# A change to a kernel

A Trainium2 kernel in Tile. Each change is traced through the code before it is run; then its result is given, and at the end why.

## The inputs

From the reference program:

~~~python
kernel_name = 'mk_sandwich_d1_jaxref_r8_993c89'
~~~

The reference program's inputs, by name, type and shape:

~~~text
L0_attn_hidden_states: float32 [32, 256, 128]
L0_attn_encoder_hidden_states: float32 [1, 256, 128]
L0_attn_scorer_logits: float32 [1, 256]
L0_attn_ln1_g: float32 [128]
L0_attn_ln1_b: float32 [128]
L0_attn_c_attn_w: float32 [128, 384]
L0_attn_c_attn_b: float32 [384]
L0_attn_attn_proj_w: float32 [128, 128]
L0_attn_attn_proj_b: float32 [128]
L0_attn_lnx_g: float32 [128]
L0_attn_lnx_b: float32 [128]
L0_attn_q_attn_w: float32 [128, 128]
L0_attn_q_attn_b: float32 [128]
L0_attn_x_kv_w: float32 [128, 256]
L0_attn_x_kv_b: float32 [256]
L0_attn_x_proj_w: float32 [128, 128]
L0_attn_x_proj_b: float32 [128]
L0_attn_ln2_g: float32 [128]
L0_attn_ln2_b: float32 [128]
L0_attn_fc_w: float32 [128, 512]
L0_attn_fc_b: float32 [512]
L0_attn_mlp_proj_w: float32 [512, 128]
L0_attn_mlp_proj_b: float32 [128]
L0_ffn_gate_w: float32 [128, 8]
L0_ffn_gate_b: float32 [8]
L0_ffn_sw1: float32 [1, 128, 256]
L0_ffn_sb1: float32 [1, 256]
L0_ffn_sw2: float32 [1, 128, 128]
L0_ffn_sb2: float32 [1, 128]
L0_ffn_rw1: float32 [8, 128, 256]
L0_ffn_rb1: float32 [8, 256]
L0_ffn_rw2: float32 [8, 128, 128]
L0_ffn_rb2: float32 [8, 128]
~~~

## The kernel

This version passes the check below. Parts that the changes do not touch are left out, as marked.

~~~python
from contextlib import ExitStack
import concourse.bass as bass
import concourse.tile as tile
from concourse import mybir
from concourse._compat import with_exitstack
from concourse.masks import make_identity
F32 = mybir.dt.float32
BF16 = mybir.dt.bfloat16
AF = mybir.ActivationFunctionType
ALU = mybir.AluOpType
AX = mybir.AxisListType
PSUM = bass.MemoryType.PSUM
P = 128
D = 128
S = 256
NH = 16
HD = 8
NG = 4
NJ = 4
FF = 512
NE = 8
EPS = 1e-5
SCALE = HD ** -0.5
NEG = -1e30
LAG = 13
V_BUFS = 4
QK_BUFS = 4
AHEAD = 7
COLS = ["ln1_g", "ln1_b", "lnx_g", "lnx_b", "ln2_g", "ln2_b", "bq", "bk", "bqx", "bkx", "bv", "bvx"]
C_FC = len(COLS)
C_B1 = C_FC + FF // P
NCOL = C_B1 + 2 * (NE + 1)
R_BO, R_BOX, R_BM, R_SC = 0, D, 2 * D, 3 * D
R_GB = R_SC + S
NROW = R_GB + NE
@with_exitstack
def transformer_moe_kernel(ctx: ExitStack, tc: tile.TileContext, ins, out: bass.AP):
    nc = tc.nc
    x_in = ins["x"]
    NT = x_in.shape[0] // P
    NB = NT // 2
    const = ctx.enter_context(tc.tile_pool(name="const", bufs=1))
    h_all = const.tile([P, NT, D], F32, name="h_all")
    xv = x_in.rearrange("(n p) d -> p n d", p=P)
    cols = const.tile([P, NCOL], F32, name="cols")
    nc.scalar.dma_start(out=cols, in_=ins["cols"])
    rows = const.tile([P, NROW], F32, name="rows")
    def weight(name, shape, src, eng):
        t = const.tile(shape, F32, name=name)
        eng.dma_start(out=t, in_=src)
        return t
# ... lines 52 to 58 left out
    def col(i):
        return cols[:, i : i + 1]
    c_of = {n: col(i) for i, n in enumerate(COLS)}
    def row(at, n):
        return rows[:, at : at + n]
    ident = const.tile([P, P], F32, name="ident")
    make_identity(nc, ident)
    ident_b = const.tile([P, P], BF16, name="ident_b")
    make_identity(nc, ident_b)
    nhalf = const.tile([P, 4], F32, name="nhalf")
    nc.gpsimd.memset(nhalf, -0.5)
    strips = const.tile([P, 9 * P + 2 * 32], BF16, name="strips")
# ... lines 71 to 74 left out
    q_spare = {cross: const.tile([HD, S], BF16, name=f"q_spare{int(cross)}") for cross in (False, True)}
    k_spare = const.tile([HD, 3, S], BF16, name="k_spare")
    parts = const.tile([1, 3, S], BF16, name="parts")
    mod32 = const.tile([P, 3 * NJ], F32, name="mod32")
    div32 = const.tile([P, 4], F32, name="div32")
    pick = const.tile([P, NJ, P], BF16, name="pick")
    def spares():
        for cross, t in q_spare.items():
            nc.gpsimd.memset(t, 0.0)
            nc.gpsimd.affine_select(out=t, in_=t, compare_op=ALU.is_ge, fill=NEG, base=2 * cross,
                                    pattern=[[1, S]], channel_multiplier=-32)
        nc.gpsimd.memset(q_spare[True][0:1], 1.0)
        nc.gpsimd.memset(k_spare, 0.0)
        first = k_spare[:, 0, :]
        nc.gpsimd.memset(first, 1.0)
        nc.gpsimd.affine_select(out=first, in_=first, compare_op=ALU.is_ge, fill=0.0, base=0,
                                pattern=[[1, S]], channel_multiplier=-32)
        nc.gpsimd.affine_select(out=first, in_=first, compare_op=ALU.is_ge, fill=0.0, base=31,
                                pattern=[[-1, S]], channel_multiplier=32)
    def diagonals():
        nc.gpsimd.memset(strips[0:32], 0.0)
        for t, n, base in ((eye, 4, 0), (eye_q[True], 5, -2)):
            nc.gpsimd.affine_select(out=t[0:32], in_=t[0:32], compare_op=ALU.not_equal, fill=1.0, base=base,
                                    pattern=[[32, n], [-1, P]], channel_multiplier=1)
        for t, m in ((tri_q, 1), (tri_k, -1)):
            nc.gpsimd.affine_select(out=t[0:32], in_=t[0:32], compare_op=ALU.is_ge, fill=NEG, base=0,
                                    pattern=[[-m, 32]], channel_multiplier=m)
        for g in range(1, NG):
            nc.sync.dma_start(out=strips[32 * g : 32 * g + 32], in_=strips[0:32])
    def logit_parts():
        left = const.tile([1, S], F32, name="left")
        nc.vector.tensor_scalar(left, rows[0:1, R_SC : R_SC + S], -3e38, None, ALU.max)
        for i in range(3):
            nc.vector.tensor_copy(parts[:, i, :], left)
            if i < 2:
                nc.vector.tensor_tensor(left, left, parts[:, i, :], ALU.subtract)
    def picks():
        nc.vector.tensor_reduce(
            mod32, ident.rearrange("p (t r) -> p r t", r=32)[:, 0 : 3 * NJ, :], AX.X, ALU.add)
        nc.vector.tensor_reduce(div32, ident.rearrange("p (t r) -> p t r", r=32), AX.X, ALU.add)
        pick_j = const.tile([P, NJ], F32, name="pick_j")
        nc.vector.tensor_reduce(pick_j, mod32.rearrange("p (t j) -> p j t", j=NJ), AX.X, ALU.add)
        nc.vector.tensor_copy(pick, pick_j.unsqueeze(2).to_broadcast([P, NJ, P]))
    bqs = const.tile([P, 2], F32, name="bqs")
    nc.vector.tensor_scalar(bqs[:, 0:1], c_of["bq"], SCALE, None, ALU.mult)
    nc.vector.tensor_scalar(bqs[:, 1:2], c_of["bqx"], SCALE, None, ALU.mult)
    ps = ctx.enter_context(tc.tile_pool(name="ps", bufs=8, space=PSUM))
    def bank(name):
        return ps.tile([P, 512], F32, tag="ps", name=name)
    out_bias = {cross: const.tile([P, 1, D], F32, name=f"out_bias{int(cross)}") for cross in (False, True)}
    def out_biases():
        for cross, name, w, at in ((False, "bv", wo, R_BO), (True, "bvx", wox, R_BOX)):
            wide = const.tile([P, P], F32, name=f"{name}_wide")
            nc.vector.tensor_copy(wide, c_of[name].to_broadcast([P, P]))
            pb = bank("pb")
            nc.tensor.matmul(pb[:, 0:D], lhsT=wide, rhs=w, start=True, stop=True)
            nc.vector.tensor_tensor(out_bias[cross][:, 0, :], pb[:, 0:D], row(at, D), ALU.add)
    def moments(pool, srcs, tag):
        n = len(srcs)
        st = pool.tile([P, n, 6], F32, tag=f"st{tag}", name="st")
        mv = pool.tile([P, n, 2], F32, tag=f"mv{tag}", name="mv")
        for i, s in enumerate(srcs):
            nc.vector.bn_stats(st[:, i, :], s)
            nc.vector.bn_aggr(mv[:, i, :], st[:, i, :])
        return mv
    def rsqrt(pool, mv, mul, add, tag):
        n = mv.shape[1]
        r = pool.tile([P, n], F32, tag=f"r{tag}", name="r")
        nc.gpsimd.tensor_scalar(r, mv[:, :, 1], mul, add, ALU.mult, ALU.add)
        nc.gpsimd.tensor_tensor(r, r, nhalf[:, 0:n], ALU.pow)
        return r
    def normed(dst, src, mv, r, i):
        nc.vector.tensor_scalar(dst, src, mv[:, i, 0:1], r[:, i : i + 1], ALU.subtract, ALU.mult)
    with ExitStack() as actx:
        wk = actx.enter_context(tc.tile_pool(name="wk", bufs=3))
        wl = actx.enter_context(tc.tile_pool(name="wl", bufs=5))
        wtp = actx.enter_context(tc.tile_pool(name="wtp", bufs=22))
        kx = actx.enter_context(tc.tile_pool(name="kx", bufs=1))
        dram = actx.enter_context(tc.tile_pool(name="dram", bufs=1, space=bass.MemoryType.DRAM))
        def transposed(srcs, g, b, dst):
            pt = bank("pt_x")
            for i, s in enumerate(srcs):
                nc.tensor.transpose(pt[:, i * P : (i + 1) * P], s, ident)
            n = len(srcs) * P
            if g is None:
                nc.scalar.copy(dst, pt[:, 0:n])
            else:
                nc.scalar.activation(dst, pt[:, 0:n], AF.Identity, bias=b, scale=g)
        def query_rows(name):
            return dram.tile([NJ, 32, 4, S], BF16, name=name)
        def key_rows(name):
            return dram.tile([NJ, 32, 4, 3, S], BF16, name=name)
        q_rows = {cross: [query_rows(f"q{int(cross)}{i}") for i in range(QK_BUFS)] for cross in (False, True)}
        k_rows = [key_rows(f"k{i}") for i in range(QK_BUFS)]
        kx_rows = key_rows("kx")
        def fill_spare(d, src):
            n = len(src.shape) - 1
            if n == 1:
                to = d.rearrange("c (g d) i t -> d (c g) i t", d=HD)[:, :, 3, :]
                nc.sync.dma_start(out=to, in_=src.unsqueeze(1).to_broadcast([HD, NJ * NG, S]))
            else:
                to = d.rearrange("c (g d) i j t -> d (c g) i (j t)", d=HD)[:, :, 3, :]
                nc.sync.dma_start(out=to, in_=src.rearrange("d j t -> d (j t)").unsqueeze(1).to_broadcast([HD, NJ * NG, 3 * S]))
        def projected(*todo):
            n = len(todo)
            pq = bank("pq")
            for i, (w, xT, _, _, _) in enumerate(todo):
                nc.tensor.matmul(pq[:, i * S : i * S + S], lhsT=w, rhs=xT, start=True, stop=True)
            x = wk.tile([P, n, S], F32, tag="qk", name="qk", bufs=2)
            for i, (_, _, bias, scale, _) in enumerate(todo):
                nc.scalar.activation(x[:, i, :], pq[:, i * S : i * S + S], AF.Identity, bias=bias, scale=scale)
            p = wk.tile([P, n, 3, S], BF16, tag="qkp", name="qkp", bufs=2)
            nc.gpsimd.tensor_copy(p[:, :, 0, :], x)
            nc.gpsimd.tensor_tensor(x, x, p[:, :, 0, :], ALU.subtract)
            nc.gpsimd.tensor_copy(p[:, :, 1, :], x)
            nc.gpsimd.tensor_tensor(p[:, :, 2, :], x, p[:, :, 1, :], ALU.subtract)
# ... lines 191 to 197 left out
        def load_queries(t, d):
            nc.sync.dma_start(out=t, in_=d.rearrange("c m i t -> (m i) c t"))
        def load_keys(t, d):
            nc.sync.dma_start(out=t.rearrange("p c j t -> p c (j t)"), in_=d.rearrange("c m i j t -> (m i) c (j t)"))
        qs = {cross: [kx.tile([P, NJ, S], BF16, name=f"qs{int(cross)}{i}") for i in range(QK_BUFS)]
              for cross in (False, True)}
        krs = [kx.tile([P, NJ, 3, S], BF16, name=f"kr{i}") for i in range(QK_BUFS)]
        krx = kx.tile([P, NJ, 3, S], BF16, name="krx")
        WINDOW = (0, 32, 82, 114)
        VW = 164
        def of_heads(t, n):
            return t.rearrange("p s (j x) -> p s j x", x=41)[:, :, :, 0:n]
        def values(w, xT, dst):
            pv = bank("pv")
            for t in range(2):
                nc.tensor.matmul(pv[:, t * D : (t + 1) * D], lhsT=xT[:, t * P : (t + 1) * P], rhs=w,
                                 start=True, stop=True)
            for t in range(2):
                nc.scalar.copy(of_heads(dst[:, t], HD),
                               pv[:, t * D : (t + 1) * D].rearrange("p (s j d) -> p s j d", j=NJ, d=HD))
        v_pads = [kx.tile([P, 2, NG, VW], F32, name=f"vpad{i}") for i in range(V_BUFS)]
        v_cross = kx.tile([P, 2, NG, VW], F32, name="vpadx")
        def value_frame(t):
            nc.vector.memset(t, 0.0)
            for kb in range(2):
                nc.vector.memset(of_heads(t[:, kb], HD + 1)[:, :, :, HD : HD + 1], 1.0)
        mps = {}
        for cross in (False, True):
            for qb in range(2):
                for i in range(2):
                    mps[cross, qb, i] = kx.tile([P, NG, 32], BF16, name=f"mparts{int(cross)}{qb}{i}")
        def max_frames(cross):
            for qb in range(2):
                for i in range(2):
                    nc.gpsimd.memset(mps[cross, qb, i], 0.0)
        encT = kx.tile([P, S], F32, name="encT")
        def encoder_rows():
            fill_spare(kx_rows, k_spare)
            to = kx_rows.rearrange("c (g d) i j t -> d (c g) i (j t)", d=HD)[0:1, :, 3, :]
            nc.sync.dma_start(out=to, in_=parts.rearrange("d j t -> d (j t)").unsqueeze(1).to_broadcast([1, NJ * NG, 3 * S]))
        def encoder_turned():
            transposed([enc[:, 0, :], enc[:, 1, :]], None, None, encT)
        def encoder_keys():
            projected((wkvx[:, 0:D], encT, c_of["bkx"], 1.0, kx_rows))
            load_keys(krx, kx_rows)
        def encoder_values():
            value_frame(v_cross)
            values(wkvx[:, D : 2 * D], encT, v_cross)
        held = {}
        def take(key, x):
            assert key not in held, key
            held[key] = x
        def give(key, x):
            assert held.pop(key) is x
        class Attention:
            def __init__(self, b, cross):
                self.b, self.cross = b, cross
                self.hs = [h_all[:, 2 * b + t, :] for t in range(2)]
                self.ms, self.mp, self.wts, self.avs, self.done = {}, {}, {}, {}, 0
            def load(self):
                self.x = wl.tile([P, 2, D], F32, tag="x", name="x")
                nc.sync.dma_start(out=self.x, in_=xv[:, 2 * self.b : 2 * self.b + 2, :])
            def spares(self):
                i = self.b % QK_BUFS
                fill_spare(q_rows[self.cross][i], q_spare[self.cross])
                if not self.cross:
                    fill_spare(k_rows[i], k_spare)
            def normed_in(self):
                self.xn = wk.tile([P, 2, D], F32, tag="xn", name="xn")
                if self.cross:
                    mv = moments(wk, self.hs, "a")
                    r = rsqrt(wk, mv, 1.0, EPS, "a")
                    for t in range(2):
                        normed(self.xn[:, t, :], self.hs[t], mv, r, t)
                else:
                    xs = [self.x[:, t, :] for t in range(2)]
                    mv = moments(wk, xs, "a")
                    r1 = rsqrt(wk, mv, 1.0, EPS, "a")
                    r2 = rsqrt(wk, mv, 1.0 + EPS, EPS * EPS, "b")
                    for t in range(2):
                        normed(self.xn[:, t, :], xs[t], mv, r2, t)
                        normed(self.hs[t], xs[t], mv, r1, t)
            def biased(self):
                h = h_all[:, 2 * self.b : 2 * self.b + 2, :]
                nc.gpsimd.tensor_tensor(h, h, out_bias[self.cross].to_broadcast([P, 2, D]), ALU.add)
            def turned(self):
                self.xT = wk.tile([P, S], F32, tag="xT", name="xT")
                n = "lnx" if self.cross else "ln1"
                transposed([self.xn[:, 0, :], self.xn[:, 1, :]], c_of[n + "_g"], c_of[n + "_b"], self.xT)
            def projections(self):
                i = self.b % QK_BUFS
                take(("qs", self.cross, i), self)
                self.qs = qs[self.cross][i]
                dq = q_rows[self.cross][i]
                if self.cross:
                    projected((wqx, self.xT, bqs[:, 1:2], SCALE, dq))
                    load_queries(self.qs, dq)
                    self.kr, self.vp = krx, v_cross
                    return
                take(("kr", i), self)
                self.kr = krs[i]
# ... lines 299 to 301 left out
                load_keys(self.kr, k_rows[i])
            def values(self):
                take(("v", self.b % V_BUFS), self)
                self.vp = v_pads[self.b % V_BUFS]
                if self.b < V_BUFS:
                    value_frame(self.vp)
                values(wqkv[:, 2 * D : 3 * D], self.xT, self.vp)
            def query_halves(self):
                out = []
                for qb in range(2):
                    n = 4 if qb == 0 and not self.cross else 2
                    out += [(qb, range(j, j + n), gp) for j in range(0, NJ, n) for gp in range(2)]
                return out
            def maxima(self, qb, js, gp):
                nk = S if qb else (P + 2 if self.cross else P)
                n = len(js)
                if qb not in self.ms:
                    self.ms[qb] = wl.tile([P, NG, NJ], F32, tag="m", name="m")
                m = self.ms[qb]
                work, tiles = {}, []
                for g in (2 * gp, 2 * gp + 1):
                    st = slice(32 * g, 32 * g + 32)
                    t3 = bank("sc")[:, 0 : n * nk].rearrange("p (c k) -> p c k", k=nk)
                    tiles.append((g, t3))
                    todo = [(nk, t3[:, c, :], self.qs[st, j, qb * P : qb * P + P], self.kr[st, j, part, 0:nk],
                             (c, part) == (0, 0)) for c, j in enumerate(js) for part in range(3)]
                    for a in range(5 if self.cross and not qb else 4):
                        k0 = qb * P + 32 * a
                        w = min(32, nk - k0)
                        todo.append((n * w, t3[:, :, k0 : k0 + w], eye_q[self.cross][st, a, :],
                                     tri_q[st, 0:w].unsqueeze(1).to_broadcast([32, n, w]), False))
                    work[g] = todo
                def after():
                    for g, t3 in tiles:
                        nc.vector.tensor_reduce(m[:, g, js[0] : js[0] + n], t3, AX.X, ALU.max, negate=True)
                return work, after
            def split(self, qb):
                m = self.ms[qb]
                mp = self.mp[qb] = mps[self.cross, qb, self.b % 2]
                r = wk.tile([P, NG, NJ], F32, tag="mr", name="mr")
                for i in range(3):
                    p = mp[:, :, NJ * i : NJ * i + NJ]
                    nc.gpsimd.tensor_copy(p, m if i == 0 else r)
                    if i < 2:
                        nc.gpsimd.tensor_tensor(r, m if i == 0 else r, p, ALU.subtract)
            def turned_maxima(self, qb):
                if qb == 0:
                    self.mT = wl.tile([P, S], BF16, tag="mT", name="mT")
                pt = ps.tile([P, P], BF16, tag="ps", name="pt_m")
                nc.tensor.transpose(pt, self.mp[qb].rearrange("p g r -> p (g r)"), ident_b)
                nc.scalar.copy(self.mT[:, qb * P : qb * P + P], pt)
            def key_halves(self):
                out = []
                for kb in range(2):
                    n = 4 if kb and not self.cross else 2
                    out += [(kb, range(j, j + n), gp) for j in range(0, NJ, n) for gp in range(2)]
                return out
            def queries(self, kb):
                q0 = 0 if kb == 0 else (P - 2 if self.cross else P)
                return q0, S - q0
            def weights(self, kb, js, gp):
                q0, nq = self.queries(kb)
                n = len(js)
                work, tiles = {}, []
                for g in (2 * gp, 2 * gp + 1):
                    st = slice(32 * g, 32 * g + 32)
                    t = bank("st")[:, 0 : n * nq]
                    t3 = t.rearrange("p (c q) -> p c q", q=nq)
                    tiles.append((g, t))
                    todo = []
                    for c, j in enumerate(js):
                        for part in range(3):
                            todo.append((nq, t3[:, c, :], self.kr[st, j, part, kb * P : kb * P + P],
                                         self.qs[st, j, q0:S], (c, part) == (0, 0)))
                        todo.append((nq, t3[:, c, :], pick[st, j, :], self.mT[st, q0:S], False))
                    for a in range(4):
                        at = 32 * a - (2 if self.cross and kb == 0 else 0)
                        skip = max(0, -at)
                        w = 32 - skip
                        todo.append((n * w, t3[:, :, at + skip : at + 32], eye[st, a, :],
                                     tri_k[st, skip:32].unsqueeze(1).to_broadcast([32, n, w]), False))
                    work[g] = todo
                def after():
                    for g, t in tiles:
                        w = wtp.tile([P, 512], F32, tag="wt", name="wt")
                        nc.scalar.activation(w[:, 0 : n * nq], t, AF.Exp)
                        for c, j in enumerate(js):
                            self.wts[kb, g, j] = w[:, c * nq : (c + 1) * nq]
                    self.done += 1
                    if self.done == len(self.key_halves()):
                        give(("qs", self.cross, self.b % QK_BUFS), self)
                        if not self.cross:
                            give(("kr", self.b % QK_BUFS), self)
                return work, after
            def weighted(self, qb):
                av = bank("av")[:, 0:S].rearrange("p (h q) -> p h q", h=2)
                todo = []
                for kb in range(2):
                    at, _ = self.queries(kb)
                    q0 = max(at, qb * P)
                    n = (qb + 1) * P - q0
                    if n > 0:
                        todo += [(kb, j, g, q0 - qb * P, q0 - at, n) for j in range(NJ) for g in range(NG)]
                for i, (kb, j, g, to, q, n) in enumerate(todo):
                    nc.tensor.matmul(
                        av[32 * g : 32 * g + 32, j // 2, to : to + n],
                        lhsT=self.vp[:, kb, g, WINDOW[j] : WINDOW[j] + 32], rhs=self.wts[kb, g, j][:, q : q + n],
                        start=i < NG, stop=i >= len(todo) - NG, skip_group_check=True)
                avs = self.avs[qb] = wk.tile([P, 2, P], F32, tag="avs", name="avs", bufs=6)
                nc.scalar.copy(avs, av)
                if qb:
                    self.wts = {}
                    if not self.cross:
                        give(("v", self.b % V_BUFS), self)
            def back(self):
                pa = bank("pa").rearrange("p (t h r) -> p t h r", t=2, h=2)
                for t in range(2):
                    for h in range(2):
                        nc.tensor.transpose(pa[:, t, h, :], self.avs[t][:, h, :], ident)
                rec = wk.tile([P, 2, 2, NG, 2], F32, tag="rec", name="rec")
                self.a = wk.tile([P, 2, NG, NJ, HD], F32, tag="a", name="a")
                for t in range(2):
# ... lines 424 to 426 left out
                    nc.vector.tensor_tensor(self.a[:, t].rearrange("p s (h j) d -> p h s j d", h=2), of[:, :, :, :, 0:HD],
                                            rec[:, t].unsqueeze(4).to_broadcast([P, 2, NG, 2, HD]), ALU.mult)
            def turned_back(self):
                pt = bank("pt_a")
                for t in range(2):
                    nc.tensor.transpose(pt[:, t * P : t * P + P],
                                        self.a[:, t].rearrange("p s j d -> p (s j d)"), ident)
                self.aT = wk.tile([P, S], F32, tag="aT", name="aT")
                nc.scalar.copy(self.aT, pt[:, 0:S])
            def joined(self):
                po = bank("po")
                for t in range(2):
                    nc.tensor.matmul(po[:, t * D : t * D + D], lhsT=self.aT[:, t * P : t * P + P],
                                     rhs=wox if self.cross else wo, start=True, stop=True)
                nc.vector.tensor_tensor(h_all[:, 2 * self.b : 2 * self.b + 2, :],
                                        po[:, 0 : 2 * D].rearrange("p (t d) -> p t d", t=2),
                                        h_all[:, 2 * self.b : 2 * self.b + 2, :], ALU.add)
        def issue(*works):
            todo = {}
            for w in works:
                for g, t in w.items():
                    todo.setdefault(g, []).extend(t)
            done = dict.fromkeys(todo, 0)
            while todo:
                g = min(todo, key=lambda g: done[g])
                cost, dst, lhsT, rhs, start = todo[g].pop(0)
                done[g] += cost + 8
                nc.tensor.matmul(dst, lhsT=lhsT, rhs=rhs, start=start, stop=False, skip_group_check=True)
                if not todo[g]:
                    del todo[g]
        pairs = [(Attention(b, False), Attention(b, True)) for b in range(NB)]
        extra, filled = {}, {}
        def on(step, f, *args):
            extra.setdefault(step, []).append((f, args))
        def full(step, cost, f, *args):
            e = step + step % 2
            if filled.get(e, 0) + cost > 1.9 and filled.get(e + 2, 0) < filled.get(e, 0):
                e += 2
            filled[e] = filled.get(e, 0) + cost
            on(e, f, *args)
            return e
        by_query, by_key, first, free = {}, {}, {}, {}
        at = begun = ended = 0
        cross = True
        while ended < NB:
            ready = ended < begun and first[ended] <= at
            cross = begun == NB or (ready and not cross) or begun - ended == AHEAD
            if cross:
                x = pairs[ended][1]
                at = max(at, first[ended])
                ended += 1
            else:
                x = pairs[begun][0]
                begun += 1
            at = max(at, *(free.get((x.cross, what, x.b % n), at) for what, n in (("qk", QK_BUFS), ("v", V_BUFS))))
            at += at % 2
            halves, keys = x.query_halves(), x.key_halves()
            s = at
            at += len(halves)
            if not x.cross:
                on(s - 22, x.load)
            on(s - 18, x.normed_in)
            if x.b < QK_BUFS:
                on(s - 17, x.spares)
            on(s + 2, x.biased)
            e = full(s - 14, 0.35, x.turned)
            e = full(e + 2, 0.5 if x.cross else 0.9, x.projections)
            assert e <= s - 8, (e, s)
            if not x.cross:
                full(e + 2, 0.55, x.values)
            for i, h in enumerate(halves):
                by_query[s + i] = (x, h)
            for qb in range(2):
                last = s + max(i for i, h in enumerate(halves) if h[0] == qb)
                on(last + 1, x.split, qb)
                e = full(last + 3, 0.13, x.turned_maxima, qb)
                assert e < s + LAG
            for i, h in enumerate(keys):
                by_key[s + LAG + i] = (x, h)
            end = s + LAG + len(keys)
            free[x.cross, "qk", x.b % QK_BUFS] = end + 14
            half = end if x.cross else s + LAG + sum(h[0] == 0 for h in keys)
            e = full(half + 1, 1.2 if x.cross else 0.9, x.weighted, 0)
            e = full(max(e, end + 1), 1.8, x.weighted, 1)
            free[x.cross, "v", x.b % V_BUFS] = e + 12
            e = full(e + 2, 0.5, x.back)
            e = full(e + 2, 0.25, x.turned_back)
            e = full(e + 2, 0.6, x.joined)
            first[x.b] = e + 20
        on(-18, spares)
        on(-15, diagonals)
        on(-13, max_frames, False)
        on(-11, picks)
        on(-9, out_biases)
        full(-5, 0.5, encoder_turned)
        on(-5, logit_parts)
        on(-4, encoder_rows)
        full(-2, 0.5, encoder_keys)
        full(0, 0.5, encoder_values)
        on(2, max_frames, True)
        with tc.manual_schedule(engines={mybir.EngineType.PE}):
            s = min(extra) // 2 * 2 - 1
            while s <= max(extra):
                works = []
                for t in (s, s + 1):
                    works += [x.maxima(*h) for x, h in [by_query[t]]] if t in by_query else []
                    works += [x.weights(*h) for x, h in [by_key[t]]] if t in by_key else []
                issue(*[w for w, _ in works])
                for _, after in works:
                    after()
                for f, args in sorted(extra.get(s, []) + extra.get(s + 1, []),
                                      key=lambda e: e[0].__name__ == "weighted"):
                    f(*args)
                s += 2
    late = ctx.enter_context(tc.tile_pool(name="late", bufs=1))
    x_all = late.tile([P, NT, D], F32, name="x_all")
    wfc = late.tile([P, FF], F32, name="wfc")
    nc.sync.dma_start(out=wfc, in_=ins["fc_w"])
    wmlp = late.tile([P, FF // P, D], F32, name="wmlp")
    nc.sync.dma_start(out=wmlp, in_=ins["mlp_proj_w"].rearrange("(c p) d -> p c d", p=P))
    wgate = late.tile([P, NE], F32, name="wgate")
    nc.sync.dma_start(out=wgate, in_=ins["gate_w"])
    for i in range(0, NT, 8):
        nc.sync.dma_start(out=x_all[:, i : i + 8, :], in_=xv[:, i : i + 8, :])
    w1 = late.tile([P, NE + 1, 2 * D], F32, name="w1")
    w2 = late.tile([P, NE + 1, D], F32, name="w2")
# ... lines 553 to 557 left out
    lg = late.tile([P, NT, NE], F32, name="lg")
    CH = 4
    NCH = NT // CH
    cwp = late.tile([P, NT, 32], BF16, name="cwp")
    nc.gpsimd.memset(cwp, 0.0)
    nc.gpsimd.memset(cwp[:, :, 3 * NE : 3 * NE + 1], 1.0)
    rank = late.tile([P, NE], F32, name="rank")
    for e in range(NE):
        nc.gpsimd.memset(rank[:, e : e + 1], float(NE - e))
    sel_e = late.tile([P, NE], F32, name="sel_e")
    nc.vector.tensor_reduce(
        sel_e, ident.rearrange("p (t r) -> p r t", r=32)[:, 0:NE, :], AX.X, ALU.add)
    for i in range(1, 3):
        more = late.tile([P, NE], F32, name=f"sel_{i}")
        nc.vector.tensor_reduce(
            more, ident.rearrange("p (t r) -> p r t", r=32)[:, NE * i : NE * i + NE, :], AX.X, ALU.add)
        nc.vector.tensor_tensor(sel_e, sel_e, more, ALU.add)
    sel = late.tile([P, NE, P], BF16, name="sel")
    nc.vector.tensor_copy(sel, sel_e.unsqueeze(2).to_broadcast([P, NE, P]))
    bias2 = late.tile([P, D], F32, name="bias2")
# ... lines 578 to 583 left out
    bias3 = late.tile([P, 3, D], BF16, name="bias3")
    def in_parts(eng, dst, src):
        for i in range(3):
            eng.tensor_copy(dst[i], src)
            if i < 2:
                eng.tensor_tensor(src, src, dst[i], ALU.subtract)
    in_parts(nc.gpsimd, [bias3[:, i, :] for i in range(3)], bias2)
    GC = 4
    def choose(pool, k):
        n = GC * CH
        t0 = k * n
        def big_t(name):
            return pool.tile([P, n, NE], F32, tag=name, name=name)
        def small_t(name):
            return pool.tile([P, n], F32, tag=name, name=name)
        def bc(a):
            return a.unsqueeze(2).to_broadcast([P, n, NE])
        rank_b = rank.unsqueeze(1).to_broadcast([P, n, NE])
        def first_of(src, mx, name):
            at = big_t(f"at{name}")
            nc.vector.tensor_tensor(at, src, bc(mx), ALU.is_equal)
            nc.vector.tensor_tensor(at, at, rank_b, ALU.mult)
            top = small_t(f"top{name}")
            nc.vector.tensor_reduce(top, at, AX.X, ALU.max)
            one = big_t(f"one{name}")
            nc.vector.tensor_tensor(one, at, bc(top), ALU.is_equal)
            return one
# ... lines 611 to 634 left out
    ch_ = ctx.enter_context(tc.tile_pool(name="choose", bufs=1))
    with ExitStack() as mctx:
        wk = mctx.enter_context(tc.tile_pool(name="wkm", bufs=3))
        gp_ = mctx.enter_context(tc.tile_pool(name="gelu", bufs=3))
        def shift(mv, r, tag):
            s = wk.tile([P, CH], F32, tag=f"s{tag}", name="s")
            nc.gpsimd.tensor_tensor(s, mv[:, :, 0], r, ALU.mult)
            nc.gpsimd.tensor_scalar(s, s, -1.0, None, ALU.mult)
            return s
        def tiles_of(t):
            return [t[:, i, :] for i in range(CH)]
        class Chunk:
            def __init__(self, c):
                self.c = c
                self.sl = slice(c * CH, c * CH + CH)
                self.hs = h_all[:, self.sl, :]
                self.xs = x_all[:, self.sl, :]
            def wide(self, name, bufs):
                return wk.tile([P, CH, D], F32, tag=name, name=name, bufs=bufs)
            def stats_in(self):
                mv = moments(wk, tiles_of(self.hs), "a")
                self.r = rsqrt(wk, mv, 1.0, EPS, "a")
                self.s = shift(mv, self.r, "a")
                self.xn = self.wide("xn", 2)
            def norm_in(self, i):
                nc.scalar.activation(self.xn[:, i, :], self.hs[:, i, :], AF.Identity,
                                     bias=self.s[:, i : i + 1], scale=self.r[:, i : i + 1])
            def residual(self):
                self.h3 = self.wide("h3", 6)
                nc.gpsimd.tensor_tensor(self.h3, self.hs, row(R_BM, D).unsqueeze(1).to_broadcast([P, CH, D]), ALU.add)
            def turned(self):
                pt = bank("pt")
                for i in range(CH):
                    nc.tensor.transpose(pt[:, i * P : (i + 1) * P], self.xn[:, i, :], ident)
                self.xT = wk.tile([P, CH * P], F32, tag="xT", name="xT")
                nc.scalar.activation(self.xT, pt, AF.Identity, bias=c_of["ln2_b"], scale=c_of["ln2_g"])
            def up(self, f):
                if f == 0:
                    self.g = gp_.tile([P, FF // P, CH * P], F32, tag="g", name="g")
                pf = bank("pf")
                nc.tensor.matmul(pf, lhsT=wfc[:, f * P : (f + 1) * P], rhs=self.xT, start=True, stop=True)
                nc.scalar.activation(self.g[:, f, :], pf, AF.Gelu_apprx_tanh, bias=col(C_FC + f))
            def down(self):
                po = bank("po").rearrange("p (i d) -> p i d", d=D)
                for i in range(CH):
                    for f in range(FF // P):
                        nc.tensor.matmul(po[:, i, :], lhsT=self.g[:, f, i * P : (i + 1) * P], rhs=wmlp[:, f, :],
                                         start=f == 0, stop=f == FF // P - 1)
                nc.vector.tensor_tensor(self.h3, po, self.h3, ALU.add)
                mv = moments(wk, tiles_of(self.h3), "b")
                self.r = rsqrt(wk, mv, 1.0, EPS, "b")
                self.s = shift(mv, self.r, "b")
            def norm_out(self, i):
                nc.scalar.activation(self.h3[:, i, :], self.h3[:, i, :], AF.Identity,
                                     bias=self.s[:, i : i + 1], scale=self.r[:, i : i + 1])
            def add(self):
                nc.gpsimd.tensor_tensor(self.xs, self.xs, self.h3, ALU.add)
            def stats_again(self):
                self.mv = moments(wk, tiles_of(self.xs), "c")
                self.r = rsqrt(wk, self.mv, 1.0, EPS, "c")
            def norm_again(self):
                self.xm = self.wide("xm", 2)
                for i in range(CH):
                    normed(self.xm[:, i, :], self.xs[:, i, :], self.mv, self.r, i)
            def turned_again(self):
                pt = bank("pt")
                for i in range(CH):
                    nc.tensor.transpose(pt[:, i * P : (i + 1) * P], self.xm[:, i, :], ident)
                nc.scalar.copy(xnT[:, self.c * CH * P : (self.c + 1) * CH * P], pt)
            def gate(self):
                pg = bank("pg")[:, 0 : CH * NE].rearrange("p (i e) -> p i e", e=NE)
                for i in range(CH):
                    t = self.c * CH + i
                    nc.tensor.matmul(pg[:, i, :], lhsT=xnT[:, t * P : (t + 1) * P], rhs=wgate, start=True, stop=True)
                nc.vector.tensor_tensor(
                    lg[:, self.sl, :], pg, row(R_GB, NE).unsqueeze(1).to_broadcast([P, CH, NE]), ALU.add)
        pieces = [(7, "norm_again"), (0, "stats_in")]
        for f in range(FF // P):
            pieces += [(3, "up", f), (1, "norm_in", f)]
        pieces += [(1, "residual"), (2, "turned"), (6, "stats_again"), (7, "turned_again")]
        pieces += [(5, "norm_out", i) for i in range(CH)]
        pieces += [(5, "add"), (4, "down"), (8, "gate")]
        chunks = [Chunk(c) for c in range(NCH)]
        chosen = [choose(ch_, k) for k in range(NCH // GC)]
        E = mybir.EngineType
        with tc.manual_schedule(engines={E.PE, E.Activation, E.DVE, E.Pool}):
            for s in range(NCH + 8):
                for at, piece, *args in pieces:
                    if 0 <= s - at < NCH:
                        getattr(chunks[s - at], piece)(*args)
                if s >= GC + 8:
                    next(chosen[0], None)
    hp = ctx.enter_context(tc.tile_pool(name="hp", bufs=2))
    wk = ctx.enter_context(tc.tile_pool(name="wke", bufs=3))
    ov = out.rearrange("(n p) d -> p n d", p=P)
    def experts(c):
        rhs = xnT[:, c * CH * P : (c + 1) * CH * P]
        pw = ps.tile([P, P], BF16, tag="ps", name="pw")
        nc.tensor.transpose(pw, cwp[:, c * CH : (c + 1) * CH, :].rearrange("p t r -> p (t r)"), ident_b)
        cwd = wk.tile([P, CH, P], BF16, tag="cwd", name="cwd")
        nc.vector.tensor_tensor(
            cwd, pw.unsqueeze(1).to_broadcast([P, CH, P]),
            div32.unsqueeze(2).to_broadcast([P, CH, P]), ALU.mult)
        h = hp.tile([P, NE + 1, CH * P], F32, tag="h", name="h")
        for e in range(NE + 1):
            pa = bank("pa")
            pb = bank("pb")
            nc.tensor.matmul(pa, lhsT=w1[:, e, 0:D], rhs=rhs, start=True, stop=True)
            nc.tensor.matmul(pb, lhsT=w1[:, e, D : 2 * D], rhs=rhs, start=True, stop=True)
            sa = wk.tile([P, CH * P], F32, tag="sa", name="sa")
            nc.scalar.activation(sa, pa, AF.Silu, bias=col(C_B1 + 2 * e))
            nc.vector.scalar_tensor_tensor(h[:, e, :], pb, col(C_B1 + 2 * e + 1), sa, ALU.add, ALU.mult)
            if e < NE:
                pc = bank("pc")
                nc.tensor.matmul(pc, lhsT=sel[:, e, :], rhs=cwd.rearrange("p t q -> p (t q)"),
                                 start=True, stop=True)
                nc.vector.tensor_tensor(h[:, e, :], h[:, e, :], pc, ALU.mult)
        yield
        po = bank("po").rearrange("p (i d) -> p i d", d=D)
        for i in range(CH):
            for e in range(NE + 1):
                nc.tensor.matmul(po[:, i, :], lhsT=h[:, e, i * P : (i + 1) * P], rhs=w2[:, e, :],
                                 start=e == 0, stop=False)
            for j in range(3):
                nc.tensor.matmul(po[:, i, :], lhsT=cwd[:, i, :], rhs=bias3[:, j, :], start=False, stop=j == 2)
        mv = moments(wk, [po[:, i, :] for i in range(CH)], "d")
        r = rsqrt(wk, mv, 1.0, EPS, "d")
        y = wk.tile([P, CH, D], F32, tag="y", name="y")
        for i in range(CH):
            normed(y[:, i, :], po[:, i, :], mv, r, i)
        nc.gpsimd.tensor_tensor(y, y, x_all[:, c * CH : (c + 1) * CH, :], ALU.add)
        nc.sync.dma_start(out=ov[:, c * CH : (c + 1) * CH, :], in_=y)
    for _ in chosen[0]:
# ... lines 768 to 777 left out
def kernel(**inputs):
# ... lines 779 to 783 left out
    def halves(b):
        return [b[..., i : i + P].reshape(-1, P) for i in range(0, b.shape[-1], P)]
# ... lines 786 to 811 left out
    for name, v in given.items():
        v = np.ascontiguousarray(v)
        arrays[f"in_{name}_dram"] = v
        ins[name] = nc.dram_tensor(f"in_{name}_dram", v.shape, mybir.dt.from_np(v.dtype), kind="ExternalInput").ap()
    o = nc.dram_tensor("out_dram", given["x"].shape, F32, kind="ExternalOutput").ap()
# ... lines 817 to 821 left out
~~~

## The check

Each version is built for the chip and then run in the instruction-level simulator with its race detector on. The run must end, and the outputs must be finite and agree with the reference within bounds. A version can fail by a data race, a semaphore race, a deadlock, NaN or inf, wrong values, a read of memory that it has not written, or a refusal by the build. The simulator fills memory that was never written with NaN and refuses most reads of bytes that still belong to an earlier tile. Tile gives a tile its slot at its first write; tiles of one tag take their slots in the order in which the code first writes them, while other ready work may be reordered; a deadlock over slots is found when the kernel is built. The race detector takes semaphore waits and drains, with what follows from them, as order. Queue order serves between TensorE's matmuls and transposes, except in the row-tile case below; on another engine it does not order a compute instruction's write after an earlier compute instruction's read, whatever the distance. It also counts as data races, when nothing orders them, two engines on one PSUM bank and 32-partition quadrant, reads included; two matmuls from different row tiles of one tiling mode into one bank and quadrant; and two Pool instructions in which different Q7 cores both read or both write the same 16 partitions, the cores being counted from each operand's start partition. A wait on an engine's compute instruction covers its earlier compute instructions. Most reads of SBUF or PSUM bytes last written under another tensor's name are refused, padding included.

## Change 1, to the kernel above

~~~diff
--- before.py
+++ after.py
@@ -118,9 +118,9 @@
     bqs = const.tile([P, 2], F32, name="bqs")
     nc.vector.tensor_scalar(bqs[:, 0:1], c_of["bq"], SCALE, None, ALU.mult)
     nc.vector.tensor_scalar(bqs[:, 1:2], c_of["bqx"], SCALE, None, ALU.mult)
-    ps = ctx.enter_context(tc.tile_pool(name="ps", bufs=8, space=PSUM))
-    def bank(name):
-        return ps.tile([P, 512], F32, tag="ps", name=name)
+    rings = {}
+    def bank(name, dtype=F32, n=512):
+        return rings["ps"].tile([P, n], dtype, tag="ps", name=name)
     out_bias = {cross: const.tile([P, 1, D], F32, name=f"out_bias{int(cross)}") for cross in (False, True)}
     def out_biases():
         for cross, name, w, at in ((False, "bv", wo, R_BO), (True, "bvx", wox, R_BOX)):
@@ -146,6 +146,8 @@
     def normed(dst, src, mv, r, i):
         nc.vector.tensor_scalar(dst, src, mv[:, i, 0:1], r[:, i : i + 1], ALU.subtract, ALU.mult)
     with ExitStack() as actx:
+        rings["sc"] = actx.enter_context(tc.tile_pool(name="ps_sc", bufs=2, space=PSUM))
+        rings["ps"] = actx.enter_context(tc.tile_pool(name="ps_a", bufs=4, space=PSUM))
         wk = actx.enter_context(tc.tile_pool(name="wk", bufs=3))
         wl = actx.enter_context(tc.tile_pool(name="wl", bufs=5))
         wtp = actx.enter_context(tc.tile_pool(name="wtp", bufs=22))
@@ -276,7 +278,8 @@
                     r2 = rsqrt(wk, mv, 1.0 + EPS, EPS * EPS, "b")
                     for t in range(2):
                         normed(self.xn[:, t, :], xs[t], mv, r2, t)
-                        normed(self.hs[t], xs[t], mv, r1, t)
+                        nc.gpsimd.tensor_scalar(self.hs[t], xs[t], mv[:, t, 0:1], r1[:, t : t + 1],
+                                                ALU.subtract, ALU.mult)
             def biased(self):
                 h = h_all[:, 2 * self.b : 2 * self.b + 2, :]
                 nc.gpsimd.tensor_tensor(h, h, out_bias[self.cross].to_broadcast([P, 2, D]), ALU.add)
@@ -318,11 +321,12 @@
                 if qb not in self.ms:
                     self.ms[qb] = wl.tile([P, NG, NJ], F32, tag="m", name="m")
                 m = self.ms[qb]
-                work, tiles = {}, []
+                work = {}
+                t4 = rings["sc"].tile([P, 2, 512], F32, tag="sc", name="sc")[:, :, 0 : n * nk].rearrange(
+                    "p g (c k) -> p g c k", k=nk)
                 for g in (2 * gp, 2 * gp + 1):
                     st = slice(32 * g, 32 * g + 32)
-                    t3 = bank("sc")[:, 0 : n * nk].rearrange("p (c k) -> p c k", k=nk)
-                    tiles.append((g, t3))
+                    t3 = t4[:, g % 2]
                     todo = [(nk, t3[:, c, :], self.qs[st, j, qb * P : qb * P + P], self.kr[st, j, part, 0:nk],
                              (c, part) == (0, 0)) for c, j in enumerate(js) for part in range(3)]
                     for a in range(5 if self.cross and not qb else 4):
@@ -332,8 +336,7 @@
                                      tri_q[st, 0:w].unsqueeze(1).to_broadcast([32, n, w]), False))
                     work[g] = todo
                 def after():
-                    for g, t3 in tiles:
-                        nc.vector.tensor_reduce(m[:, g, js[0] : js[0] + n], t3, AX.X, ALU.max, negate=True)
+                    nc.vector.tensor_reduce(m[:, 2 * gp : 2 * gp + 2, js[0] : js[0] + n], t4, AX.X, ALU.max, negate=True)
                 return work, after
             def split(self, qb):
                 m = self.ms[qb]
@@ -347,7 +350,7 @@
             def turned_maxima(self, qb):
                 if qb == 0:
                     self.mT = wl.tile([P, S], BF16, tag="mT", name="mT")
-                pt = ps.tile([P, P], BF16, tag="ps", name="pt_m")
+                pt = bank("pt_m", BF16, P)
                 nc.tensor.transpose(pt, self.mp[qb].rearrange("p g r -> p (g r)"), ident_b)
                 nc.scalar.copy(self.mT[:, qb * P : qb * P + P], pt)
             def key_halves(self):
@@ -458,11 +461,14 @@
         extra, filled = {}, {}
         def on(step, f, *args):
             extra.setdefault(step, []).append((f, args))
-        def full(step, cost, f, *args):
-            e = step + step % 2
-            if filled.get(e, 0) + cost > 1.9 and filled.get(e + 2, 0) < filled.get(e, 0):
-                e += 2
-            filled[e] = filled.get(e, 0) + cost
+        def full(step, cost, f, *args, reach=4):
+            columns = f.__name__ == "weighted"
+            def price(e):
+                busy = filled.get(e, [])
+                mixed = any(c != columns for c, _ in busy)
+                return max(0, sum(t for _, t in busy) + cost - 1.6) + 0.3 * mixed + 0.1 * (e - step)
+            e = min(range(step + step % 2, step + reach + 1, 2), key=price)
+            filled.setdefault(e, []).append((columns, cost))
             on(e, f, *args)
             return e
         by_query, by_key, first, free = {}, {}, {}, {}
@@ -484,13 +490,13 @@
             s = at
             at += len(halves)
             if not x.cross:
-                on(s - 22, x.load)
-            on(s - 18, x.normed_in)
+                on(s - 24, x.load)
+            on(s - 20, x.normed_in)
             if x.b < QK_BUFS:
-                on(s - 17, x.spares)
+                on(s - 19, x.spares)
             on(s + 2, x.biased)
-            e = full(s - 14, 0.35, x.turned)
-            e = full(e + 2, 0.5 if x.cross else 0.9, x.projections)
+            e = full(s - 16, 0.5, x.turned)
+            e = full(e + 2, 0.6 if x.cross else 1.1, x.projections, reach=min(4, s - 8 - e - 2))
             assert e <= s - 8, (e, s)
             if not x.cross:
                 full(e + 2, 0.55, x.values)
@@ -499,31 +505,35 @@
             for qb in range(2):
                 last = s + max(i for i, h in enumerate(halves) if h[0] == qb)
                 on(last + 1, x.split, qb)
-                e = full(last + 3, 0.13, x.turned_maxima, qb)
+                e = full(last + 3, 0.13, x.turned_maxima, qb, reach=s + LAG - last - 4)
                 assert e < s + LAG
             for i, h in enumerate(keys):
                 by_key[s + LAG + i] = (x, h)
             end = s + LAG + len(keys)
             free[x.cross, "qk", x.b % QK_BUFS] = end + 14
             half = end if x.cross else s + LAG + sum(h[0] == 0 for h in keys)
-            e = full(half + 1, 1.2 if x.cross else 0.9, x.weighted, 0)
-            e = full(max(e, end + 1), 1.8, x.weighted, 1)
+            e = full(half + 1, 1.2 if x.cross else 0.9, x.weighted, 0, reach=2)
+            e = full(max(e, end + 1), 1.8, x.weighted, 1, reach=2)
             free[x.cross, "v", x.b % V_BUFS] = e + 12
             e = full(e + 2, 0.5, x.back)
             e = full(e + 2, 0.25, x.turned_back)
             e = full(e + 2, 0.6, x.joined)
-            first[x.b] = e + 20
-        on(-18, spares)
-        on(-15, diagonals)
-        on(-13, max_frames, False)
-        on(-11, picks)
-        on(-9, out_biases)
-        full(-5, 0.5, encoder_turned)
+            first[x.b] = e + 22
+        on(-20, spares)
+        on(-17, diagonals)
+        on(-15, max_frames, False)
+        on(-13, picks)
+        on(-11, out_biases)
+        full(-5, 0.5, encoder_turned, reach=2)
         on(-5, logit_parts)
         on(-4, encoder_rows)
-        full(-2, 0.5, encoder_keys)
-        full(0, 0.5, encoder_values)
+        full(-2, 0.4, encoder_keys, reach=2)
+        full(0, 0.4, encoder_values)
         on(2, max_frames, True)
+        import collections
+        print(collections.Counter(''.join(sorted({'C' if c else 'w' for c,_ in v})) for v in filled.values()), 'steps', max(by_key), 'at', at)
+        print([round(sum(t for _,t in filled.get(e,[])),1) for e in range(min(filled),max(filled),2)])
+        print(sum(1 for e in range(200) if e not in by_query), sum(1 for e in range(60,400) if e not in by_query), sum(1 for e in range(60,400) if e not in by_key))
         with tc.manual_schedule(engines={mybir.EngineType.PE}):
             s = min(extra) // 2 * 2 - 1
             while s <= max(extra):
@@ -538,6 +548,7 @@
                                       key=lambda e: e[0].__name__ == "weighted"):
                     f(*args)
                 s += 2
+    rings["ps"] = ctx.enter_context(tc.tile_pool(name="ps", bufs=8, space=PSUM))
     late = ctx.enter_context(tc.tile_pool(name="late", bufs=1))
     x_all = late.tile([P, NT, D], F32, name="x_all")
     wfc = late.tile([P, FF], F32, name="wfc")
@@ -729,7 +740,7 @@
     ov = out.rearrange("(n p) d -> p n d", p=P)
     def experts(c):
         rhs = xnT[:, c * CH * P : (c + 1) * CH * P]
-        pw = ps.tile([P, P], BF16, tag="ps", name="pw")
+        pw = bank("pw", BF16, P)
         nc.tensor.transpose(pw, cwp[:, c * CH : (c + 1) * CH, :].rearrange("p t r -> p (t r)"), ident_b)
         cwd = wk.tile([P, CH, P], BF16, tag="cwd", name="cwd")
         nc.vector.tensor_tensor(
~~~

### Trace

**Step 1. Hunks in order.**
- `ps` (8 one-bank slots) goes. `bank()` now reads `rings["ps"]`.
- In `actx`: pool `ps_sc`, 2 slots, and pool `ps_a`, 4 slots.
- `normed_in`: the write of `self.hs[t]` moves from Vector to Pool.
- `maxima`: one `[P, 2, 512]` tile for both groups, with one `tensor_reduce`.
- `turned_maxima` and `pw` take their bf16 tile through `bank`.
- `full` gets a price and a `reach`.
- - Offsets move: load -24, normed_in -20, turned -16, `first` = e + 22, and the early steps from `spares` to `out_biases`.
- Prints are added.
- `rings["ps"]` becomes an 8-slot pool after `actx` closes.

**Step 2. PSUM space and names.** An `sc` tile is 2 x 512 x 4 = 4096 bytes, two banks; two slots take 4 banks, and `ps_a` takes 4 more. That makes 8, the whole PSUM. Every printed `bank` call before the last hunk runs from the step loop, after `rings["ps"]` is set. The later pool opens once the two are closed. Space is settled.

**Step 3. The wide reduction.** For `n=4, nk=128`, `t4` is `[P,2,4,128]`, and the output `m[:, 2*gp:2*gp+2, js[0]:js[0]+n]` is `[P,2,4]`. For cross with qb=0, `n*nk` = 2*130 = 260, within a bank. Groups 2gp and 2gp+1 map to `g % 2` = 0 and 1, so different row tiles write different banks of the tile. Every column read gets its first write from a `(c, part) == (0, 0)` start or from a later matmul over cleared bits. One PSUM input is legal for Vector.

**Step 4. Pool's `tensor_scalar`.** Its operands `xs[t]`, `mv` and `r1` are SBUF fp32; nothing of PSUM reaches Pool. Different 128-partition instructions start at partition 0, so each core keeps its own partitions. Tile orders it before `biased`.

**Step 5. Ranges in `full`.** Can a range be empty? Projections: turned lies in s-16..s-12, so at the latest the step is s-10 with reach 2. For `turned_maxima`, self has steps s+4 (reach 8) and s+8 (reach 4); cross has s+6 (6) and s+10 (2). All end at s+12 < s+13, so the assert holds. `encoder_turned` has only -4.

**Step 6. `take` and `give`.** A self's `free` for v is e+12, and `values` may fall as early as s-12. With s = e+12 both would land in one pair, and the sort puts weighted last, so `take` would precede `give`. Self 1 (s=6, end=25): `weighted` 1 has candidates 26 (busy 0.6, price 1.1) and 28 (0.4), so e=28 and self 5 starts at 40. `values` at 28 would cost 0.75+0.3, against about 0.2 at 30, so it lands on 30. The price keeps them apart there.

**Step 7. Lives of `wt` tiles.** `wtp` has 22 slots. Each key half writes two tiles: a self has 6 halves (12 tiles), a cross 8 halves (16). In a cross, kb=1 starts at query 126, so both kb serve both qb; every tile lives until `weighted` 1. In the loop a pair (odd, even) first issues all its matmuls, then the exps, then the extras. Every `s` is even, so `end` = s+13+8 is odd, and the next block's halves come in the pairs (end, end+1), (end+2, end+3), (end+4, end+5), four tiles each. When is `weighted` 1 placed?

**Step 8. The alternating phase.** A self at s-6, then a cross at s. The self's tail falls on: `weighted` 1 s+14, back s+16, turned_back s+18, joined s+20. The cross has `weighted` 0 at step s+22, empty, so end+1. For `weighted` 1, s+22 costs 1.2+1.8-1.6 = 1.4 and s+24 costs 0.2+0.2 = 0.4: end+3. Live tiles: 16 + 8 = 24 against 22. In the pair (end+2, end+3) the last two exps have no `wt` slot and keep two of the four `ps_a` slots. The extras and `av` can still use the other two, `weighted` 1 runs, and the exps go on. This phase survives, with little to spare.

**Step 9. Two crosses in succession.** Once `begun == NB`, only crosses are left. `AHEAD` is 7 and selfs run well ahead, so several remain. Their `first` has passed, and the four-slot qk wait (end+14) does not bind the second. Let c start at s and c+1 at s1 = s+8. From step 8, c has `weighted` 1 at s+24, back s+26, turned_back s+28, joined s+30 = s1+22.

For c+1, end+1 = s1+22. `weighted` 0 there: 0.6+1.2-1.6 = 0.2, plus 0.3 mixed, 0.5. At end+3: empty, 0.2. It takes end+3. `weighted` 1 then chooses between end+3 (1.4) and end+5 (0.2+0.2 = 0.4): end+5.

**Step 10. Following that to the slots.** c+2 follows at once, so its halves fill all three pairs.
- After (end, end+1): 16 + 4 = 20 `wt` tiles.
- In (end+2, end+3): two exps take slots 21 and 22; two find none and hold two `ps_a` banks. `weighted` 0 runs, yet frees no `wt` tile.
- In (end+4, end+5): `issue` needs four new `st` banks. Two are free. The first two fill them, but their exps also need `wt` slots, behind the two waiting ones. The third `st` tile's first matmul has no bank.

TensorE is under `tc.manual_schedule(engines={mybir.EngineType.PE})`, so `weighted` 1, which would release `wt`, stands behind that matmul. The exps wait on `weighted` 1, and it waits on the exps. With the former 8 shared slots, six held `st` banks would still have left two for `av`.

**Step 11. Rest.** The `pw` and `pt_m` shapes are unchanged. The prints use defined names. Parts of back, choose, kernel, projected and projections are left out; the cycle needs none of them, only that NB is several blocks, which `GC * CH` = 16 tiles per choice implies.

**Step 12. Weighing.** Pool operands, the reduction, ranges and the PSUM total hold. The cycle in step 10 follows from the printed schedule and slot counts, independent of timing. The forecast is a deadlock over slots, found at build; the residual doubt is the exact step placement.

Verdict before the run: it deadlocks (chance of passing: 10 in 100).

### Result

The version deadlocked.

~~~text
DeadlockException: Deadlock detected!
Tile wt_32284 (needed by I-32285, InstActivation from kernel.py::390) is waiting for a slot of tag 'wt' (without tag= or offset=, a tile's tag is its name) of pool 'wtp' (bufs=22); all of that tag's slots are held by wt_31629, wt_31631, wt_31634, wt_31636, wt_31775, wt_31777, wt_31780, wt_31782, wt_31924, wt_31926, wt_31929, wt_31931, wt_32069, wt_32071, wt_32074, wt_32076, wt_32184, wt_32186, wt_32189, wt_32191, wt_32280, wt_32282.
Tile st_32331 (needed by I-32335, InstMatmult from kernel.py::457) is waiting for a slot of tag 'ps' of pool 'ps_a' (bufs=4); all of that tag's slots are held by st_32209, st_32210, st_32329, st_32330.
If the tiles on a line above must be live at the same time, raise bufs= for their tag or give some of them another tag.
  line 828, in kernel: with tile.TileContext(nc) as tc:
~~~

## Trying a fix

Steps 9 and 10 found this fault: `wt_32284` is a 23rd tile in `wtp`'s 22 slots, and `st_32331` faces `st_32209`, `st_32210`, `st_32329` and `st_32330` in `ps_a`. A cross's `weighted` 0 must stay at end+1, so that `weighted` 1 cannot pass end+3; no extra space is needed.

~~~diff
--- before.py
+++ after.py
@@ -513,5 +513,5 @@
             free[x.cross, "qk", x.b % QK_BUFS] = end + 14
             half = end if x.cross else s + LAG + sum(h[0] == 0 for h in keys)
-            e = full(half + 1, 1.2 if x.cross else 0.9, x.weighted, 0, reach=2)
+            e = full(half + 1, 1.2 if x.cross else 0.9, x.weighted, 0, reach=0 if x.cross else 2)
             e = full(max(e, end + 1), 1.8, x.weighted, 1, reach=2)
             free[x.cross, "v", x.b % V_BUFS] = e + 12
~~~

For every cross, `weighted` 1 now has only end+1 and end+3. At most 16 + 8 = 24 `wt` tiles are then wanted: two exps wait on two `ps_a` banks, and two banks remain for the extras and `av`, as in step 8. A self reaches 12 + 8 = 20. SBUF and PSUM totals stay. Later placements shift, so an extra that needs more than two banks, or a fault hidden behind the deadlock, is the remaining risk; it looks small. Chance of passing: 86 in 100.

The patched version passed the check.

The pass confirms that holding a cross's `weighted` 0 at end+1 is enough; it does not show that the stuck blocks were successive crosses, nor was the patched version run on a chip. It cures the fault and adds no wait: the split pools and the wide reduction stay. It gives up the price's choice of step for this one piece. In a 24-tile pair two exps still wait for `wt` slots.

## Why change 1 failed

The deciding rule is the check's: tiles of one tag take slots in writing order, and a tile that finds none waits for a release, here one that stands later in TensorE's manual order.

Before the change eight shared banks gave slack: six held would have left two. The old rule, `> 1.9`, also kept the case of step 9 earlier: 0.6+1.2 = 1.8 leaves `weighted` 0 at end+1, and `weighted` 1 goes to end+3.

On a chip. The build stops while the instructions are being ordered, so no program exists and nothing reaches a chip.

The trace in hindsight. Step 10 decided it, with the placement from step 9; its count of tiles and banks holds.

Step 6 is false in one number: "about 0.2 at 30". Step 30 already holds `back` of self 1 (0.5) and `weighted` 0 of self 2 (0.9), so `values` costs 0.35+0.3+0.2 = 0.85. That is still below 1.05 at 28, so the placement stands.

The doubt about step placement is settled as to the cycle; that the blocks are successive crosses stays likely, since the message names none. Step 11's "several blocks" holds: the printed `chosen[0]` exists only if NT is at least 16, so NB is at least 8. The patched version still relies on step 8: 24 `wt` tiles wanted against 22, with two banks left for the work that frees them.

To carry over. When a shared PSUM pool is split and a step scheduler is repriced, work out the latest step of the work that frees a tile, and count the SBUF tiles and banks that the steps before it, in TensorE's manual order, must hold.
